# A change to a kernel

A Trainium2 kernel in raw Bass. Each change is traced through the code before it is run; then its result is given, and at the end why.

## The inputs

From the reference program:

~~~python
kernel_name = 'mk_xattn_ffn_d1_seqx_r4_7cc1a6'
~~~

The reference program's inputs, by name, type and shape:

~~~text
x: float32 [4, 1024, 256]
ctx_1024: float32 [4, 77, 256]
L0_xattn_w_q: float32 [256, 256]
L0_xattn_b_q: float32 [256]
L0_xattn_w_kv: float32 [512, 256]
L0_xattn_b_kv: float32 [512]
L0_xattn_w_out: float32 [256, 256]
L0_xattn_b_out: float32 [256]
L0_ffn_wg: float32 [256, 8]
L0_ffn_fc1_w: float32 [8, 1024, 256]
L0_ffn_fc1_b: float32 [8, 1024]
L0_ffn_fc2_w: float32 [8, 1024, 256]
L0_ffn_fc2_b: float32 [8, 256]
L0_ffn_ln_gamma: float32 [256]
L0_ffn_ln_beta: float32 [256]
~~~

## The kernel

This version passes the check below. Parts that the changes do not touch are left out, as marked.

~~~python
import concourse.bass as bass
from concourse import mybir
from contextlib import ExitStack
def xattn_moe_kernel(nc, x, ctxT, wqT, bq, wkT, bk, wvT, bv, woT, bo, wg, w1T, b1T, w2, b2, gamma, beta, out):
    f32, f32r, bf16, i32 = mybir.dt.float32, mybir.dt.float32r, mybir.dt.bfloat16, mybir.dt.int32
    ALU, ACT, AX = mybir.AluOpType, mybir.ActivationFunctionType, mybir.AxisListType.X
    ds = bass.ds
    P = 128
    N, D = x.shape
    NT = N // P
    DC = D // P
    _, NB, NK = ctxT.shape
    TPB = NT // NB
    NH, DH = 16, 16
    HH = NH // 2
    KC = HH // 2 * NK
    KH = HH * NK
    NJ = 5
    JW = 124
    JS = JW - 1
    VW = P + HH
    assert JS * (NJ - 1) + JW == KH
    NE, _, HID = w1T.shape
# ... lines 24 to 32 left out
    PAIRS = NT // 2
# ... lines 34 to 40 left out
    def wait(engine, sem, value):
        if not isinstance(value, int) or value > 0:
            engine.wait_ge(sem, value)
    def in_register(engine, value):
        return value if isinstance(value, int) else engine.snap(value)
    def within(t, n):
        return not isinstance(t, int) or 0 <= t < n
# ... lines 48 to 51 left out
    with root:
        def sb(name, shape, dt=f32, where=root):
            return where.enter_context(nc.sbuf_tensor(name, shape, dt))
        X = sb("X", [P, NT, D])
# ... lines 56 to 70 left out
        A = only_attn
        KH_hi = sb("KH_hi", [P, NB * 2 * KH], f32r, A)
        KH_lo = sb("KH_lo", [P, NB * 2 * KH], f32r, A)
        VB = sb("VB", [JW, NB * 2 * NJ * VW], f32, A)
        probs = sb("probs", [P, 2, 2 * KH], f32, A)
        probsT = sb("probsT", [JW, 2 * NJ, P], f32, A)
        wq_hi, wq_lo, wo_hi, wo_lo = (sb(n, [P, DC, D], f32r, A) for n in ("wq_hi", "wq_lo", "wo_hi", "wo_lo"))
        wg_sb = sb("wg_sb", [P, DC, P], f32, A)
        bq_sb, bk_sb = sb("bq_sb", [P, DC], f32, A), sb("bk_sb", [P, DC], f32, A)
        bv_sb, bo_sb = sb("bv_sb", [P, D], f32, A), sb("bo_sb", [P, D], f32, A)
        head_of_feature = sb("head_of_feature", [P, HH], f32, A)
        head_of_row = sb("head_of_row", [JW, NJ, HH], f32, A)
# ... lines 83 to 100 left out
        S = ExitStack()
        ctx_sb = sb("ctx_sb", [P, DC, NB * NK], f32, S)
        kT = sb("kT", [P, DC, NB * NK], f32, S)
        kT_hi, kT_lo = sb("kT_hi", [P, DC, NB * NK], f32r, S), sb("kT_lo", [P, DC, NB * NK], f32, S)
        v_sb = sb("v_sb", [NK, NB, D], f32, S)
        key_of_row = sb("key_of_row", [NK, HH, NK], f32, S)
        wq_sb, wk_sb, wv_sb, wo_sb = (sb(n, [P, DC, D], f32, S) for n in ("wq_sb", "wk_sb", "wv_sb", "wo_sb"))
# ... lines 108 to 136 left out
        w2_hi, w2_lo = sb("w2_hi", [P, 2, HJ, D], f32r, M), sb("w2_lo", [P, 2, HJ, D], f32r, M)
        b2_sb = sb("b2_sb", [P, NE, D], f32, M)
        xg = sb("xg", [P, 2, 2, D], f32, M)
# ... lines 140 to 142 left out
        y_sb = sb("y_sb", [P, 2, 2, D], f32, M)
# ... lines 144 to 149 left out
        res = sb("res", [P, NT, D], f32, C)
        z = sb("z", [P, NT, D], f32, C)
# ... lines 152 to 154 left out
        banks = root.enter_context(nc.psum_tensor("banks", [P, 8, 512], f32))
        PT, PV, TR, PJ = 4, 5, 6, 7
        QB, LB = 0, 1
        XT, YB = 4, 5
        for name in (
            "load_small load_wq load_wkv load_wo load_ctx load_wg load_b1 load_b2 load_gb load_w1 load_w2 trash_zeroed gates_stored "
            "cleared half_made ident_made masks_made wg_cleared zero_made v_ones_made k_lo_made route_consts "
            "rstd1_made x_biased rstd2_made xn1_centred xn2_centred xn2_made column_made b1_copied w_lo_made beta_added rstd3_made z_scaled "
            "kT_made xn1T_hi_made q_hi_made pT_made probs_made valsT_hi_made xn2T_made logits_made router_exp row_made "
            "xT_hi_made h_made y_scaled w_hi_made z_made "
            "kT_done v_done v_rows_done xn1T_done q_done scores_done pT_done pv_done valsT_done out_done "
            "xn2T_done logits_done counted placed rows_transposed fc1_done fc2_done "
            "kT_split v_made v_placed k_hi_made wq_split wo_split st1_made mv1_made var1_made xn1_made "
# ... lines 168 to 170 left out
        ).split():
            sems[name] = root.enter_context(nc.semaphore(name))
        def sem(name):
            return sems[name]
        def dma_sem(name):
            return root.enter_context(nc.semaphore(name))
        load_x = [dma_sem(f"load_x{i}") for i in range(4)]
        load_small, load_wq, load_wkv, load_wo = sem("load_small"), sem("load_wq"), sem("load_wkv"), sem("load_wo")
        load_ctx, load_wg, load_b1, load_b2 = sem("load_ctx"), sem("load_wg"), sem("load_b1"), sem("load_b2")
        load_gb, load_w1, load_w2 = sem("load_gb"), sem("load_w1"), sem("load_w2")
        xn_stored = [dma_sem(f"xn_stored{u}") for u in range(2)]
        gathered = [dma_sem(f"gathered{u}") for u in range(2)]
        scattered = [dma_sem(f"scattered{u}") for u in range(2)]
        load_gate = [dma_sem(f"load_gate{u}") for u in range(2)]
# ... lines 185 to 194 stand in the diff
            for i in (PAIRS - 2, PAIRS - 1, PAIRS):
                step(i, 0)
                step(i, 1)
            step(PAIRS + 1, 0)
        def expert_steps(engine, step):
            for c in range(SPE):
                step(0, c)
            with engine.Fori(0, 3) as g:
                for c in range(SPE, 3 * SPE):
                    step(g, c)
            for c in range(7 * SPE, NST + 3):
                step(0, c)
        def combine_steps(engine, step):
            for c in range(RING):
                step(0, c)
            with engine.Fori(1, NG // RING) as j:
                for c in range(RING):
                    step(j, c)
            for c in range(4):
                step(NG // RING, c)
        def batch_of(t):
            if isinstance(t, int):
                return t // TPB
            return nc.s_assert_within(t >> 3, 0, NB - 1,
                                      skip_runtime_bounds_check_because="t is a token tile of the loop, below 32")
        EARLY, LATE = slice(0, NT - 4), slice(NT - 4, NT)
        def within_st(g, c):
            return not isinstance(g, int) or 0 <= 10 * g + c < NST
# ... lines 223 to 228 left out
        def _(sp):
            sp.dma_start(ctx_sb[:], ctxT.rearrange("(c p) b k -> p c (b k)", p=P)).then_inc(load_ctx, 16)
            sp.dma_start(wk_sb[:], wkT.rearrange("(c p) o -> p c o", p=P)).then_inc(load_wkv, 16)
            sp.dma_start(X[:, 0:4, :], x_t[:, 0:4, :]).then_inc(load_x[0], 16)
            sp.dma_start(wv_sb[:], wvT.rearrange("(c p) o -> p c o", p=P)).then_inc(load_wkv, 16)
            sp.dma_start(wq_sb[:], wqT.rearrange("(c p) o -> p c o", p=P)).then_inc(load_wq, 16)
            for n, (a, b) in enumerate(((4, 12), (12, 22), (22, NT))):
                sp.dma_start(X[:, a:b, :], x_t[:, a:b, :]).then_inc(load_x[n + 1], 16)
            sp.dma_start(wo_sb[:], woT.rearrange("(c p) o -> p c o", p=P)).then_inc(load_wo, 16)
# ... lines 238 to 240 left out
            sp.dma_start(sum_rows[N:N + 4 * P, :].rearrange("(q p) d -> p q d", p=P),
                         zero_row[:].unsqueeze(1).to_broadcast([P, 4, D])).then_inc(sem("trash_zeroed"), 16)
            sp.dma_start(gamma_sb[:], row(gamma)).then_inc(load_gb, 16)
            sp.dma_start(beta_sb[:], row(beta)).then_inc(load_gb, 16)
            def store_xn(i, u):
                if within(2 * i + u - 3, NT):
                    sp.wait_ge(sem("xn2_made"), 2 * i + u - 2)
                    for rows in (xn_t, sum_t):
                        sp.dma_start(rows[:, ds(2 * i + u - 3, 1), :].rearrange("p a d -> p (a d)"),
                                     xn2[:, 1 - u, :]).then_inc(xn_stored[1 - u], 16)
            attention_steps(sp, store_xn)
            sp.wait_ge(sem("logits_made"), NT)
            sp.dma_start(b2_sb[:], b2.rearrange("(a e) d -> a e d", a=1).to_broadcast([P, NE, D])).then_inc(load_b2, 16)
# ... lines 254 to 262 left out
            for g in range(NG + 6):
                if within(g, NG):
                    c, t = g % RING, slice(g * GT, (g + 1) * GT)
                    wait(sp, load_res[c], 16 * (g // RING))
# ... lines 267 to 273 left out
        def _(pool):
            g = nc.gpsimd
            g.memset(ident[:], 0.0).then_inc(sem("cleared"), 1)
            g.memset(key_of_row[:], 0.0).then_inc(sem("cleared"), 1)
            g.memset(head_of_feature[:], 1.0).then_inc(sem("cleared"), 1)
            g.memset(head_of_row[:], 1.0).then_inc(sem("cleared"), 1)
            g.memset(minus_half[:], -0.5).then_inc(sem("half_made"), 1)
            pool.wait_ge(sem("cleared"), 4)
            g.affine_select(out=ident[:], in_=ident[:], compare_op=ALU.not_equal, fill=1.0, base=0,
                            pattern=[[-1, P]], channel_multiplier=1).then_inc(sem("ident_made"), 1)
            g.affine_select(out=key_of_row[:], in_=key_of_row[:], compare_op=ALU.not_equal, fill=1.0, base=0,
                            pattern=[[0, HH], [-1, NK]], channel_multiplier=1).then_inc(sem("masks_made"), 1)
            g.affine_select(out=head_of_feature[:], in_=head_of_feature[:], compare_op=ALU.is_ge, fill=0.0, base=0,
                            pattern=[[-DH, HH]], channel_multiplier=1).then_inc(sem("cleared"), 1)
            g.affine_select(out=head_of_row[:], in_=head_of_row[:], compare_op=ALU.is_ge, fill=0.0, base=0,
                            pattern=[[JS, NJ], [-NK, HH]], channel_multiplier=1).then_inc(sem("cleared"), 1)
            pool.wait_ge(sem("cleared"), 6)
            g.affine_select(out=head_of_feature[:], in_=head_of_feature[:], compare_op=ALU.is_ge, fill=0.0,
                            base=DH - 1, pattern=[[DH, HH]], channel_multiplier=-1).then_inc(sem("masks_made"), 1)
            g.affine_select(out=head_of_row[:], in_=head_of_row[:], compare_op=ALU.is_ge, fill=0.0,
                            base=NK - 1, pattern=[[-JS, NJ], [NK, HH]], channel_multiplier=-1).then_inc(sem("cleared"), 1)
            pool.wait_ge(sem("cleared"), 7)
            g.memset(head_of_row[0:1, 1:NJ, :], 0.0).then_inc(sem("masks_made"), 1)
            g.memset(wg_sb[:], 0.0).then_inc(sem("wg_cleared"), 1)
            g.memset(zero_row[:], 0.0).then_inc(sem("zero_made"), 1)
            pool.wait_ge(sem("masks_made"), 3)
            vb = VB[:].rearrange("r (b f j w) -> r (b f) j w", f=2, j=NJ, w=VW)
            for bf in range(2 * NB):
                g.tensor_copy(vb[:, bf, :, P:VW], head_of_row[:]).then_inc(sem("v_ones_made"), 1)
            def rstd_first(j):
# ... lines 304 to 317 stand in the diff
            pool.wait_ge(sem("cleared"), 9)
            g.affine_select(out=upper[:], in_=upper[:], compare_op=ALU.is_ge, fill=-1.0, base=0,
                            pattern=[[1, P]], channel_multiplier=-1).then_inc(sem("route_consts"), 1)
            g.memset(keep_going[:, :, 0:1], 0.0).then_inc(sem("route_consts"), 1)
            g.iota(iota_lo[:], pattern=[[1, P]], base=0, channel_multiplier=0,
# ... lines 323 to 331 left out
            g.iota(first_of[:], pattern=[[-1, NE]], base=NE, channel_multiplier=0,
                   allow_small_or_imprecise_dtypes=True).then_inc(sem("route_consts"), 1)
            def bias(j):
                if within(j, PAIRS):
                    pool.wait_ge(sem("xn1_made"), 2 * j + 2)
# ... lines 337 to 343 stand in the diff
                rows = X[:, ds(tile, 1), :].rearrange("p a d -> p (a d)")
                g.tensor_tensor(out, rows, mean.to_broadcast([P, D]), ALU.subtract).then_inc(sem(name), 1)
            def scale(out, rstd, name):
                g.tensor_tensor(out, out, rstd.to_broadcast([P, D]), ALU.mult).then_inc(sem(name), 1)
            def step(i, u):
                t = 2 * i + u
                if u == 1 and within(i + 2, PAIRS):
                    for w in range(2):
                        if w == 0:
                            pool.wait_ge(sem("xn1T_done"), i + 2)
                            pool.wait_ge(sem("rstd1_made"), i + 3)
                        centre(xn1[:, w, :], t + 3 + w, mv1[:, w, 0:1], "xn1_centred")
                    pool.wait_ge(sem("xn1_centred"), 2 * (i + 1))
                    for w in range(2):
                        scale(xn1[:, w, :], rstd1[:, w:w + 1], "xn1_made")
                if within(t - 2, NT):
                    pool.wait_ge(sem("var2_made"), t - 1)
                    g.tensor_tensor(rstd2[:, u:u + 1], var2[:, u:u + 1], minus_half[:, 0:1], ALU.pow)\
                        .then_inc(sem("rstd2_made"), 1)
                    wait(pool, sem("xn2T_done"), t - 3)
                    wait(pool, xn_stored[u], 32 * (i - 1))
                    centre(xn2[:, u, :], t - 2, mv2[:, u, 0:1], "xn2_centred")
                    pool.wait_ge(sem("rstd2_made"), t - 1)
                    pool.wait_ge(sem("xn2_centred"), t - 1)
                    scale(xn2[:, u, :], rstd2[:, u:u + 1], "xn2_made")
                if u == 0:
                    bias(i + 1)
                    rstd_first(i + 2)
            attention_steps(pool, step)
            def gather(st):
                if within(st, NST):
                    u = st % 2
                    wait(pool, sem("rows_transposed"), st - 1)
# ... lines 377 to 380 left out
            def gather_gates(st):
                if within(st, NST):
                    u, k = st % 2, st % (2 * SPE)
                    wait(pool, load_gate[u], 32 * (st // 2))
                    wait(pool, sem("y_scaled"), st + 1 - 2 * SPE)
# ... lines 386 to 389 left out
            def scatter(st):
                if within(st, NST):
                    u = st % 2
                    wait(pool, scattered[1 - u], 32 * ((st + 1) // 2))
                    pool.wait_ge(sem("y_scaled"), st + 1)
                    for q in range(2):
                        g.indirect_dma_start(sum_rows, bass.IndirectOffsetOnAxis(ap=slot_ids[:, st, 1, q:q + 1], axis=0),
                                             y_sb[:, u, q, :], None, bounds_check=N + 4 * P - 1, oob_is_err=False,
                                             compute_op=ALU.add).then_inc(scattered[u], 16)
            def split_quarter(e, n):
                par = e % 2
                wait(pool, sem("fc2_done"), SPE * (e - 1))
                wait(pool, load_w1 if n < 2 else load_w2, 16 * (e + 1))
# ... lines 403 to 406 left out
                g.tensor_tensor(lo, raw, hi.bitcast(f32), ALU.subtract).then_inc(sem("w_lo_made"), 1)
# ... lines 408 to 411 left out
            for k in range(NC // CH):
                pool.wait_ge(sem("onehot_made"), 2 * k + 1)
                wait(pool, sem("placed"), CH * (k - 1))
                g.tensor_tensor(oh_id[:, k % 2, :, 1, :], oh_hi[:, k % 2],
                                col_no[:, k * CH:(k + 1) * CH].unsqueeze(2).to_broadcast([P, CH, NS]), ALU.mult)\
                    .then_inc(sem("column_made"), 1)
            pool.wait_ge(sem("ids_made"), 1)
            for u in range(2):
                pool.wait_ge(xn_stored[u], 32 * PAIRS)
# ... lines 421 to 427 left out
            for st in range(NST + 2):
# ... lines 429 to 431 left out
                if st < NT:
                    g.tensor_tensor(X[:, st, :], X[:, st, :], beta_sb[:], ALU.add).then_inc(sem("beta_added"), 1)
# ... lines 434 to 436 left out
            def combine(j, c):
# ... lines 438 to 442 left out
                if within(s - 2, NG):
                    for q in range(GT):
                        pool.wait_ge(sem("z_made"), GT * (s - 2) + q + 1)
                        zt = z[:, ds((s - 2) * GT + q, 1), :].rearrange("p a d -> p (a d)")
                        g.tensor_tensor(zt, zt, gamma_sb[:], ALU.mult).then_inc(sem("z_scaled"), 1)
            combine_steps(pool, combine)
        @block.scalar
        def _(act):
            a = nc.scalar
            act.dma_start(bq_sb[:], bq).then_inc(load_small, 16)
            act.dma_start(bk_sb[:], bk).then_inc(load_small, 16)
            act.dma_start(bv_sb[:], row(bv)).then_inc(load_small, 16)
            act.dma_start(bo_sb[:], row(bo)).then_inc(load_small, 16)
            act.dma_start(b1_sb[:], b1T).then_inc(load_b1, 16)
            act.wait_ge(sem("wg_cleared"), 1)
            act.dma_start(wg_sb[:, :, 0:NE], wg.rearrange("(c p) e -> p c e", p=P)).then_inc(load_wg, 16)
            act.wait_ge(load_small, 16 * 4)
            for f in range(DC):
                act.wait_ge(sem("kT_done"), f + 1)
                a.activation(kT[:, f, :], banks[:, f, 0:NB * NK], ACT.Identity, bias=bk_sb[:, f:f + 1])\
                    .then_inc(sem("kT_made"), 1)
# ... lines 464 to 479 left out
            def step(i, u):
                t = 2 * i + u
                if isinstance(i, int) and i == PAIRS + 1:
                    router_exp(0, EARLY)
                def probs_transposed(n):
                    if within(t - 1, NT):
                        f, w = n // 2, (3, 2)[n % 2]
                        j0 = NJ * f + 3 * (n % 2)
                        act.wait_ge(sem("pT_done"), 4 * (t - 1) + n + 1)
                        a.activation(probsT[:, j0:j0 + w, :].rearrange("r j q -> r (j q)"),
                                     banks[0:JW, PT, 0:w * P], ACT.Copy).then_inc(sem("pT_made"), 1)
                def exp(f):
                    if within(t, NT):
                        act.wait_ge(sem("shifted"), 2 * t + f + 1)
                        e = probs[:, u, f * KH:(f + 1) * KH]
                        a.activation(e, e, ACT.Exp, scale=SCALE).then_inc(sem("probs_made"), 1)
                probs_transposed(0)
                if within(t - 2, NT):
                    act.wait_ge(sem("valsT_done"), t - 1)
                    a.activation(valsT_hi[:].rearrange("p c q -> p (c q)"), banks[:, TR, 0:256], ACT.Copy)\
                        .then_inc(sem("valsT_hi_made"), 1)
                probs_transposed(1)
                exp(0)
                if u == 0:
                    first_layernorm(i + 1)
                else:
                    queries(i + 1)
                probs_transposed(2)
                exp(1)
                probs_transposed(3)
                if within(t - 3, NT):
                    act.wait_ge(sem("xn2T_done"), t - 2)
                    a.activation(xn2T[:].rearrange("p c q -> p (c q)"), banks[:, TR, 256:512], ACT.Copy)\
                        .then_inc(sem("xn2T_made"), 1)
                    done = in_register(act, t - 2)
                    act.wait_ge(load_wg, 16)
                    act.wait_ge(sem("logits_done"), done)
                    a.activation(logits[:, ds(t - 3, 1), :].rearrange("p a e -> p (a e)"), banks[:, PJ, 256:256 + NE],
                                 ACT.Copy).then_inc(sem("logits_made"), 1)
            attention_steps(act, step)
            router_exp(1, LATE)
            def rows_of_chunk(k):
                act.wait_ge(sem("onehot_made"), 2 * k + 1)
                wait(act, sem("placed"), CH * (k - 1))
                a.activation(oh_id[:, k % 2, :, 0, :], oh_hi[:, k % 2], ACT.Copy, scale=my_row[:, 0:1])\
                    .then_inc(sem("row_made"), 1)
            def split_quarter(e, par, n):
                wait(act, sem("fc2_done"), SPE * (e - 1))
                wait(act, load_w1 if n < 2 else load_w2, 16 * (e + 1))
# ... lines 529 to 552 left out
            def expert_step(gq, c):
                rows_hi(gq, c + 1)
                if within_st(gq, c):
                    st = 10 * gq + c
                    for j in range(HJ):
                        if j % 2 == 0:
                            wait(act, sem("h_lo_made"), 4 * (st - 1) + j // 2 + 1)
# ... lines 560 to 579 left out
        def _(pe):
            t_ = nc.tensor
            def mm3(o, a_hi, a_lo, b_hi, b_lo, first, last):
                t_.matmul(o, a_hi, b_hi, start=first, stop=False)
                t_.matmul(o, a_hi, b_lo, start=False, stop=False)
                return t_.matmul(o, a_lo, b_hi, start=False, stop=last)
            pe.wait_ge(load_ctx, 16)
            pe.wait_ge(load_wkv, 32)
            for f in range(DC):
                for c in range(DC):
                    m = t_.matmul(banks[:, f, 0:NB * NK], wk_sb[:, c, f * P:(f + 1) * P], ctx_sb[:, c, :],
                                  start=(c == 0), stop=(c == DC - 1))
                m.then_inc(sem("kT_done"), 1)
            for b in range(NB):
                for c in range(DC):
# ... lines 595 to 611 stand in the diff
                    for v in range(2):
                        for c in range(DC):
                            m = t_.transpose(banks[:, LB, c * 256 + v * P:c * 256 + (v + 1) * P],
                                             xn1[:, v, c * P:(c + 1) * P], ident[:])
                    m.then_inc(sem("xn1T_done"), 1)
            def queries(j):
                if within(j, PAIRS):
                    pe.wait_ge(sem("xn1T_hi_made"), j + 1)
                    pe.wait_ge(sem("xn1T_lo_made"), j + 1)
                    for f in range(DC):
                        for c in range(DC):
                            fs = slice(f * P, (f + 1) * P)
# ... lines 624 to 639 stand in the diff
                        pe.wait_ge(sem("q_hi_made"), DC * (i + 1))
                        pe.wait_ge(sem("q_lo_made"), DC * (i + 1))
                        wait(pe, sem("shifted"), 2 * (t - 1) + f + 1)
                        if f == 0 and u == 1 and within(i + 1, PAIRS):
                            pe.wait_ge(sem("xn1T_hi_made"), i + 2)
                            pe.wait_ge(sem("xn1T_lo_made"), i + 2)
# ... lines 646 to 650 left out
                def transpose_probs(n):
                    if within(t - 1, NT):
# ... lines 653 to 655 left out
                        wait(pe, sem("pT_made"), 4 * (t - 1) + n)
                        for j in range(j0, j0 + w):
                            m = t_.transpose(banks[0:JW, PT, (j - j0) * P:(j - j0 + 1) * P],
                                             probs[:, 1 - u, f * KH + j * JS:f * KH + j * JS + JW], ident[:])
                        m.then_inc(sem("pT_done"), 1)
                def weigh_values(n):
                    if within(t - 1, NT):
# ... lines 663 to 665 left out
                        if n == 0:
                            wait(pe, sem("vals_made"), t - 1)
                        pe.wait_ge(sem("pT_made"), 4 * (t - 1) + n + 1)
                        for j in range(j0, j0 + w):
                            m = t_.matmul(banks[:, PV, f * VW:(f + 1) * VW], probsT[:, NJ * f + j, :],
                                          VB[:, ds(((2 * b + f) * NJ + j) * VW, VW)],
                                          start=(j == 0), stop=(j == NJ - 1))
# ... lines 673 to 676 left out
                if within(t - 2, NT):
                    pe.wait_ge(sem("vals_made"), t - 1)
                    wait(pe, sem("xn2T_made"), t - 3)
                    for c in range(DC):
                        m = t_.transpose(banks[:, TR, c * P:(c + 1) * P], vals[:, c * P:(c + 1) * P], ident[:])
# ... lines 682 to 685 left out
                if within(i + 1, PAIRS):
# ... lines 687 to 692 left out
                if within(t - 2, NT):
                    pe.wait_ge(sem("valsT_hi_made"), t - 1)
                    pe.wait_ge(sem("valsT_lo_made"), t - 1)
                    wait(pe, sem("logits_made"), t - 3)
                    for c in range(DC):
                        m = mm3(banks[:, PJ, 0:D], valsT_hi[:, c, :], valsT_lo[:, c, :], wo_hi[:, c, :], wo_lo[:, c, :],
# ... lines 699 to 702 left out
                if within(t - 3, NT):
# ... lines 704 to 707 left out
                    for c in range(DC):
                        m = t_.transpose(banks[:, TR, 256 + c * P:256 + (c + 1) * P],
# ... lines 710 to 712 left out
                if within(t - 3, NT):
                    pe.wait_ge(sem("xn2T_made"), t - 2)
                    if within(t - 2, NT):
                        pe.wait_ge(sem("x2_made"), t - 1)
                    for c in range(DC):
                        m = t_.matmul(banks[:, PJ, 256:256 + P], xn2T[:, c, :], wg_sb[:, c, :],
# ... lines 719 to 725 stand in the diff
            t_.matmul(banks[:, 0, :], ones_bf[:], flat, start=True, stop=True).then_inc(sem("counted"), 1)
            t_.matmul(banks[:, 1, :], upper[:], flat, start=True, stop=True).then_inc(sem("counted"), 1)
            for n in range(NC):
                k, w, c = n // CH, n // CH % 2, n % CH
                if c == 0:
                    pe.wait_ge(sem("onehot_made"), 2 * (k + 1))
                    pe.wait_ge(sem("row_made"), k + 1)
                    pe.wait_ge(sem("column_made"), k + 1)
                t_.matmul(banks[:, 2, 0:2 * NS], oh_lo[:, w, c, :], oh_id[:, w, c].rearrange("p a s -> p (a s)"),
                          start=(n == 0), stop=(n == NC - 1)).then_inc(sem("placed"), 1)
            def transpose_rows(gq, c):
                if within_st(gq, c):
# ... lines 738 to 740 left out
                    wait(pe, sem("xT_hi_made"), st)
                    wait(pe, sem("xT_lo_made"), st)
                    for q in range(2):
                        for k in range(DC):
                            m = t_.transpose(banks[:, XT, k * 256 + q * P:k * 256 + (q + 1) * P],
                                             xg[:, u, q, k * P:(k + 1) * P], ident[:])
                    m.then_inc(sem("rows_transposed"), 1)
            def fc1(gq, c):
                if within_st(gq, c):
# ... lines 750 to 755 left out
                    for j in range(HJ):
                        if j % 2 == 0:
                            wait(pe, sem("h_made"), HJ * (st - 1) + j + 2)
# ... lines 759 to 764 left out
            def fc2(gq, c):
                if within_st(gq, c):
# ... lines 767 to 770 left out
                    wait(pe, sem("y_made"), st - 1)
                    for q in range(2):
                        qs = slice(q * P, (q + 1) * P)
                        for j in range(HJ):
                            if q == 0 and j % 2 == 0:
                                pe.wait_ge(sem("h_lo_made"), 4 * st + j // 2 + 1)
                            m = mm3(banks[:, YB + u, q * D:(q + 1) * D], h_hi[:, u, j, qs], h_lo[:, u, j, qs],
# ... lines 778 to 783 left out
                fc2(gq, c - 1)
            expert_steps(pe, expert_step)
        @block.vector
        def _(dve):
            v = nc.vector
            def split(hi, lo, raw, name):
# ... lines 790 to 800 stand in the diff
                        v.bn_stats(st1[:, u, :], X[:, ds(2 * j + u, 1), :].rearrange("p a d -> p (a d)"))\
                            .then_inc(sem("st1_made"), 1)
            def aggregate(j):
                if within(j, PAIRS):
                    for u in range(2):
                        v.bn_aggr(mv1[:, u, :], st1[:, u, :]).then_inc(sem("mv1_made"), 1)
                    dve.wait_ge(sem("mv1_made"), 2 * j + 2)
                    wait(dve, sem("rstd1_made"), j)
                    v.tensor_scalar_add(var1[:], mv1[:, :, 1], EPS_LN).then_inc(sem("var1_made"), 1)
            def normalise_first(j):
                if within(j, PAIRS):
                    dve.wait_ge(sem("rstd1_made"), j + 1)
                    wait(dve, sem("xn1T_done"), j)
                    for u in range(2):
                        v.tensor_scalar(xn1[:, u, :], X[:, ds(2 * j + u, 1), :].rearrange("p a d -> p (a d)"),
                                        mv1[:, u, 0:1], rstd1[:, u:u + 1], ALU.subtract, ALU.mult)\
                            .then_inc(sem("xn1_made"), 1)
            def first_lo(j):
                if within(j, PAIRS):
                    dve.wait_ge(sem("xn1T_hi_made"), j + 1)
                    v.tensor_tensor(xn1T_lo[:].rearrange("p c t -> p (c t)"), banks[:, LB, :],
                                    xn1T_hi[:].rearrange("p c t -> p (c t)").bitcast(f32), ALU.subtract)\
                        .then_inc(sem("xn1T_lo_made"), 1)
            def queries_lo(j):
                if within(j, PAIRS):
                    for f in range(DC):
                        dve.wait_ge(sem("q_hi_made"), DC * (j + 1))
# ... lines 828 to 874 stand in the diff
                    dve.wait_ge(sem("pv_done"), t - 1)
                    pv = banks[:, PV, 0:2 * VW].rearrange("p (f w) -> p f w", w=VW)
                    v.reciprocal(rden[:], pv[:, :, P:VW]).then_inc(sem("rden_made"), 1)
                    dve.wait_ge(sem("rden_made"), t - 1)
                    v.tensor_tensor(vals[:].rearrange("p (f h d) -> p f h d", f=2, d=DH),
                                    pv[:, :, 0:P].rearrange("p f (h d) -> p f h d", d=DH),
                                    rden[:].unsqueeze(3).to_broadcast([P, 2, HH, DH]),
                                    ALU.mult).then_inc(sem("vals_made"), 1)
                def shift(f):
                    if within(t, NT):
                        s = banks[:, 2 * f:2 * f + 2, 0:KC].rearrange("p c (h k) -> p c h k", k=NK)
# ... lines 886 to 888 left out
                    if f == 1 and u == 0:
                        row_stats(i + 2)
                    if within(t, NT):
                        dve.wait_ge(sem("max_made"), 2 * t + f + 1)
                        wait(dve, sem("pT_made"), 4 * (t - 2) + 2 * f + 2)
                        v.tensor_tensor(probs[:, u, f * KH:(f + 1) * KH].rearrange("p (c h k) -> p c h k", c=2, k=NK),
                                        s, rowmax[:, f, :].rearrange("p (c h) -> p c h", c=2).unsqueeze(3)
                                        .to_broadcast([P, 2, HH // 2, NK]),
                                        ALU.subtract).then_inc(sem("shifted"), 1)
                shift(0)
                if within(t - 2, NT):
                    dve.wait_ge(sem("valsT_hi_made"), t - 1)
                    v.tensor_tensor(valsT_lo[:].rearrange("p c q -> p (c q)"), banks[:, TR, 0:256],
                                    valsT_hi[:].rearrange("p c q -> p (c q)").bitcast(f32), ALU.subtract)\
# ... lines 903 to 906 left out
                if within(t - 2, NT):
                    dve.wait_ge(sem("out_done"), t - 1)
                    dve.wait_ge(sem("x_biased"), t - 1)
                    if u == 0 and within(i + 2, PAIRS):
                        dve.wait_ge(sem("st1_made"), 2 * i + 6)
                    xt = X[:, ds(t - 2, 1), :].rearrange("p a d -> p (a d)")
                    v.tensor_tensor(xt, banks[:, PJ, 0:D], xt, ALU.add).then_inc(sem("x2_made"), 1)
                elif u == 0 and within(i + 2, PAIRS):
                    dve.wait_ge(sem("st1_made"), 2 * i + 6)
                if u == 0:
                    aggregate(i + 2)
                    first_lo(i + 1)
                if within(t - 2, NT):
                    dve.wait_ge(load_x[3], 16)
                    dve.wait_ge(sem("x2_made"), t - 1)
                    v.bn_stats(st2[:, u, :], xt).then_inc(sem("st2_made"), 1)
                    dve.wait_ge(load_x[3], 16)
                    dve.wait_ge(sem("st2_made"), t - 1)
# ... lines 925 to 931 stand in the diff
                ins.then_inc(sem("routed"), 1)
                dve.wait_ge(sem("routed"), done[0])
            def top_two(part, tiles):
                n = tiles.stop - tiles.start
                def over_e(x2):
                    return x2.unsqueeze(2).to_broadcast([P, n, NE])
# ... lines 938 to 940 left out
                v.tensor_tensor(sc, lg, over_e(tsum[:, tiles]), ALU.subtract).then_inc(sem("router_shifted"), 1)
                dve.wait_ge(sem("router_exp"), part + 1)
                then(v.tensor_reduce(tsum[:, tiles], sc, AX, ALU.add))
                then(v.reciprocal(trec[:, tiles], tsum[:, tiles]))
                then(v.tensor_tensor(sc2, sc, over_e(trec[:, tiles]), ALU.mult))
                for r in range(NR):
                    then(v.tensor_reduce(tmax[:, r, tiles], sc2, AX, ALU.max))
                    then(v.tensor_tensor(wh, sc2, over_e(tmax[:, r, tiles]), ALU.is_equal))
                    then(v.tensor_tensor(wh, wh, first_of[:].unsqueeze(1).to_broadcast([P, n, NE]), ALU.mult))
# ... lines 950 to 952 left out
                    if r == 0:
                        dve.wait_ge(sem("sel_made"), NR * part + 1)
                        then(v.scalar_tensor_tensor(sc2, sel[:, 0, tiles], -2.0, sc2, ALU.mult, ALU.add))
# ... lines 956 to 961 left out
            then(v.tensor_tensor_scan(scan_e[:].rearrange("p e c -> p (e c)"),
                                      keep_going[:].rearrange("p e c -> p (e c)"),
                                      count_e[:].rearrange("p e c -> p (e c)"), 0.0, ALU.mult, ALU.add))
            flat_place = place[:].rearrange("p r t e -> p (r t) e")
            then(v.tensor_tensor(flat_place, banks[:, 1, :].rearrange("p (c e) -> p c e", e=NE),
                                 scan_e[:].rearrange("p e c -> p c e"), ALU.add))
            then(v.tensor_tensor(flat_place, flat_place, sel[:].rearrange("p r t e -> p (r t) e"), ALU.mult))
            then(v.tensor_reduce(loc[:], flat_place, AX, ALU.add))
            then(v.tensor_scalar(kept[:], loc[:], float(CAP), None, ALU.is_le))
            pick = tpick[:].rearrange("p r t -> p (r t)")
            then(v.scalar_tensor_tensor(pos[:], pick, -float(CAP), loc[:], ALU.mult, ALU.add))
            then(v.tensor_scalar_add(pos[:], pos[:], float(NE * CAP - 1)))
            then(v.tensor_scalar(slot_lo[:], pos[:], -(P - 1) / 2.0, 1.0 / P, ALU.add, ALU.mult))
            then(v.tensor_copy(hi_i[:], slot_lo[:]))
            then(v.tensor_copy(slot_hi[:], hi_i[:]))
            then(v.scalar_tensor_tensor(slot_lo[:], slot_hi[:], -float(P), pos[:], ALU.mult, ALU.add))
            then(v.tensor_scalar_add(slot_hi[:], slot_hi[:], 1.0))
            then(v.tensor_tensor(slot_hi[:], slot_hi[:], kept[:], ALU.mult))
            then(v.tensor_scalar_add(slot_hi[:], slot_hi[:], -1.0))
            for k in range(NC // CH):
                w, cols = k % 2, slice(k * CH, (k + 1) * CH)
                wait(dve, sem("placed"), CH * (k - 1))
                v.tensor_tensor(oh_hi[:, w], iota_hi[:].unsqueeze(1).to_broadcast([P, CH, NS]),
                                slot_hi[:, cols].unsqueeze(2).to_broadcast([P, CH, NS]), ALU.is_equal)\
                    .then_inc(sem("onehot_made"), 1)
                v.tensor_tensor(oh_lo[:, w], iota_lo[:].unsqueeze(1).to_broadcast([P, CH, P]),
                                slot_lo[:, cols].unsqueeze(2).to_broadcast([P, CH, P]), ALU.is_equal)\
                    .then_inc(sem("onehot_made"), 1)
            then(v.tensor_tensor(tsum[:], tmax[:, 0, :], tmax[:, 1, :], ALU.add))
            then(v.tensor_scalar_max(tsum[:], tsum[:], EPS_GATE))
            then(v.reciprocal(trec[:], tsum[:]))
            then(v.tensor_tensor(gates[:], tmax[:], trec[:].unsqueeze(1).to_broadcast([P, NR, NT]), ALU.mult))
            gflat = gates[:].rearrange("p r t -> p (r t)")
            v.tensor_tensor(gflat, gflat, kept[:], ALU.mult).then_inc(sem("gates_made"), 1)
# ... lines 996 to 999 left out
            then(v.scalar_tensor_tensor(sid[:], empty[:], float(P), tab[:, 0:NS], ALU.mult, ALU.add))
            then(v.tensor_scalar(above[:], sid[:], float(N + P), -float(N), ALU.is_ge, ALU.mult))
            then(v.tensor_tensor(sid[:], sid[:], above[:], ALU.add))
            v.tensor_scalar(slot_ids[:, :, 0, :], sid[:].rearrange(pair, q=2), -float(P), 0.0, ALU.add, ALU.max)\
                .then_inc(sem("ids_made"), 1)
            then(v.scalar_tensor_tensor(above[:], empty[:], 0.0, trash[:].rearrange("p s q -> p (s q)"),
                                        ALU.is_equal, ALU.mult))
            v.scalar_tensor_tensor(slot_ids[:, :, 1, :], sid[:].rearrange(pair, q=2), -float(P),
                                   above[:].rearrange(pair, q=2), ALU.add, ALU.add).then_inc(sem("ids_made"), 1)
            dve.wait_ge(sem("ids_made"), 2)
            then(v.scalar_tensor_tensor(sid[:], tab[:, 0:NS], float(NC), empty[:], ALU.mult, ALU.add))
            v.tensor_scalar(slot_ids[:, :, 2, :], sid[:].rearrange(pair, q=2), -1.0, 0.0, ALU.add, ALU.max)\
# ... lines 1012 to 1021 left out
            def expert_step(gq, c):
                if within_st(gq, c - 2):
# ... lines 1024 to 1026 left out
                    wait(dve, scattered[u], 32 * (5 * gq + (c - 2) // 2))
                    v.tensor_tensor(y_sb[:, u], banks[:, YB + u, :].rearrange("p (q d) -> p q d", d=D),
                                    b2_sb[:, ds(e, 1), :].to_broadcast([P, 2, D]), ALU.add).then_inc(sem("y_made"), 1)
                rows_lo(gq, c + 1)
                if within_st(gq, c):
                    st, u = 10 * gq + c, c % 2
                    for n in range(HJ // 2):
# ... lines 1034 to 1036 left out
                        if n == 0:
                            wait(dve, sem("fc2_done"), st - 1)
                        v.tensor_copy(hi, raw).then_inc(sem("h_hi_made"), 1)
                        dve.wait_ge(sem("h_hi_made"), 4 * st + n + 1)
                        v.tensor_tensor(lo, raw, hi.bitcast(f32), ALU.subtract).then_inc(sem("h_lo_made"), 1)
            expert_steps(dve, expert_step)
            dve.wait_ge(sem("beta_added"), NT)
            def combine(j, c):
# ... lines 1045 to 1050 left out
                if within(s - 1, NG):
                    r = (c - 1) % RING
                    dve.wait_ge(sem("rstd3_made"), s)
                    v.scalar_tensor_tensor(nmr_d[:, r, :], mv_d[:, r, :, 0], -1.0, rstd_d[:, r, :],
                                           ALU.mult, ALU.mult).then_inc(sem("nmr_made"), 1)
                if within(s, NG):
                    dve.wait_ge(sem("st3_made"), GT * (s + 1))
                if within(s - 4, NG):
                    t = ds((s - 4) * GT, GT)
                    dve.wait_ge(sem("z_scaled"), GT * (s - 3))
                    v.tensor_tensor(z[:, t, :], z[:, t, :], X[:, t, :], ALU.add).then_inc(sem("out_made"), 1)
# ... lines 1062 to 1109 left out
~~~

## The check

Each version is built for the chip and then run in the instruction-level simulator with its race detector on. The run must end, and the outputs must be finite and agree with the reference within bounds. A version can fail by a data race, a semaphore race, a deadlock, NaN or inf, wrong values, a read of memory that it has not written, or a refusal by the build. The simulator fills memory that was never written with NaN and refuses most reads of bytes that still belong to an earlier tile.

## Change 1, to the kernel above

~~~diff
--- before.py
+++ after.py
@@ -185,10 +185,12 @@
         load_res = [dma_sem(f"load_res{u}") for u in range(RING)]
         stored = dma_sem("stored")
         block = root.enter_context(nc.Block())
-        def attention_steps(engine, step):
+        def attention_steps(engine, step, spread=None):
             for i in (0, 1, 2):
-                step(i, 0)
-                step(i, 1)
+                for u in (0, 1):
+                    step(i, u)
+                    if spread is not None and 2 * i + u < NB - 1:
+                        spread(2 * i + u + 1)
             with engine.Fori(3, PAIRS - 2) as i:
                 step(i, 0)
                 step(i, 1)
@@ -304,14 +306,18 @@
                 if within(j, PAIRS):
                     pool.wait_ge(sem("var1_made"), j + 1)
                     g.tensor_tensor(rstd1[:], var1[:], minus_half[:, 0:2], ALU.pow).then_inc(sem("rstd1_made"), 1)
-            rstd_first(0)
-            pool.wait_ge(sem("kT_split"), 2 * DC)
-            for f in range(DC):
-                for b in range(NB):
+            def spread_lo(b):
+                for f in range(DC):
                     g.tensor_tensor(KH_lo[:, (b * 2 + f) * KH:(b * 2 + f + 1) * KH].rearrange("p (h k) -> p h k", k=NK),
                                     kT_lo[:, f, b * NK:(b + 1) * NK].unsqueeze(1).to_broadcast([P, HH, NK]),
                                     head_of_feature[:].unsqueeze(2).to_broadcast([P, HH, NK]),
                                     ALU.mult).then_inc(sem("k_lo_made"), 1)
+            rstd_first(0)
+            pool.wait_ge(sem("kT_split"), 2 * DC)
+            spread_lo(0)
+            rstd_first(1)
+            for b in range(1, NB):
+                spread_lo(b)
             g.memset(ones_bf[:], 1.0).then_inc(sem("route_consts"), 1)
             g.memset(upper[:], 0.0).then_inc(sem("cleared"), 1)
             g.memset(keep_going[:], 1.0).then_inc(sem("cleared"), 1)
@@ -337,7 +343,6 @@
                     for v in range(2):
                         xt = X[:, ds(2 * j + v, 1), :].rearrange("p a d -> p (a d)")
                         g.tensor_tensor(xt, xt, bo_sb[:], ALU.add).then_inc(sem("x_biased"), 1)
-            rstd_first(1)
             pool.wait_ge(load_small, 16 * 4)
             bias(0)
             def centre(out, tile, mean, name):
@@ -595,17 +600,15 @@
                     m = t_.matmul(banks[0:NK, 2 + b // 2, (b % 2) * D:(b % 2 + 1) * D],
                                   ctx_sb[:, c, b * NK:(b + 1) * NK], wv_sb[:, c, :], start=(c == 0), stop=(c == DC - 1))
                 m.then_inc(sem("v_done"), 1)
-            pe.wait_ge(sem("masks_made"), 3)
-            rows = key_of_row[:].rearrange("k h r -> k (h r)")
-            for n in range(NB * NJ):
-                b, j = divmod(n, NJ)
-                if j == 0:
-                    pe.wait_ge(sem("v_made"), b + 1)
-                wait(pe, sem("v_placed"), n - 3)
-                t_.matmul(banks[0:JW, 4 + n % 4, 0:D], rows[:, j * JS:j * JS + JW], v_sb[:, b, :],
-                          start=True, stop=True).then_inc(sem("v_rows_done"), 1)
-            pe.wait_ge(sem("v_placed"), NB * NJ)
-            pe.wait_ge(sem("ident_made"), 1)
+            def spread(b, banks_of):
+                pe.wait_ge(sem("masks_made"), 3)
+                pe.wait_ge(sem("v_made"), b + 1)
+                rows = key_of_row[:].rearrange("k h r -> k (h r)")
+                for j in range(NJ):
+                    n = b * NJ + j
+                    wait(pe, sem("v_placed"), n + 1 - len(banks_of))
+                    t_.matmul(banks[0:JW, banks_of[n % len(banks_of)], 0:D], rows[:, j * JS:j * JS + JW], v_sb[:, b, :],
+                              start=True, stop=True).then_inc(sem("v_rows_done"), 1)
             def first_layernorm(j):
                 if within(j, PAIRS):
                     pe.wait_ge(sem("xn1_made"), 2 * j + 2)
@@ -624,16 +627,28 @@
                             m = mm3(banks[:, QB, f * 256:(f + 1) * 256], wq_hi[:, c, fs], wq_lo[:, c, fs],
                                     xn1T_hi[:, c, :], xn1T_lo[:, c, :], c == 0, c == DC - 1)
                     m.then_inc(sem("q_done"), 1)
+            pe.wait_ge(sem("ident_made"), 1)
+            pe.wait_ge(sem("kT_made"), DC)
             first_layernorm(0)
             pe.wait_ge(sem("wq_split"), 2)
             queries(0)
-            pe.wait_ge(sem("k_hi_made"), 2 * NB)
-            pe.wait_ge(sem("k_lo_made"), 2 * NB)
-            pe.wait_ge(sem("wo_split"), 2)
-            pe.wait_ge(load_wg, 16)
-            pe.wait_ge(sem("v_ones_made"), 2 * NB)
+            spread(0, (4, 5))
+            pe.wait_ge(sem("v_made"), NB)
+            pe.wait_ge(sem("k_hi_made"), 2)
+            pe.wait_ge(sem("k_lo_made"), 2)
             def step(i, u):
                 t = 2 * i + u
+                if isinstance(i, int) and t == 1:
+                    pe.wait_ge(sem("v_placed"), NJ)
+                    pe.wait_ge(sem("v_ones_made"), 2 * NB)
+                if isinstance(i, int) and t == 2:
+                    pe.wait_ge(sem("wo_split"), 2)
+                    pe.wait_ge(sem("v_placed"), NB * NJ)
+                if isinstance(i, int) and t == 3:
+                    pe.wait_ge(load_wg, 16)
+                if isinstance(i, int) and t == 5:
+                    pe.wait_ge(sem("k_hi_made"), 2 * NB)
+                    pe.wait_ge(sem("k_lo_made"), 2 * NB)
                 def scores(f):
                     if within(t, NT):
                         b = batch_of(t)
@@ -719,7 +734,11 @@
                                       start=(c == 0), stop=(c == DC - 1))
                     m.then_inc(sem("logits_done"), 1)
                 weigh_values(3)
-            attention_steps(pe, step)
+            def spread_rest(b):
+                if b == 1:
+                    for n in range(1, NB):
+                        spread(n, (TR, PJ))
+            attention_steps(pe, step, spread_rest)
             pe.wait_ge(sem("route_consts"), 9)
             pe.wait_ge(sem("sel_made"), 2 * NR)
             flat = sel[:].rearrange("p r t e -> p (r t e)")
@@ -790,11 +809,6 @@
                 v.tensor_copy(hi[:], raw[:]).then_inc(sem(name), 1)
                 dve.wait_ge(sem(name), 1)
                 v.tensor_tensor(lo[:], raw[:], hi[:].bitcast(f32), ALU.subtract).then_inc(sem(name), 1)
-            def stats_first(j):
-                if within(j, PAIRS):
-                    row_stats(j)
-                    dve.wait_ge(sem("st1_made"), 2 * j + 2)
-                    aggregate(j)
             def row_stats(j):
                 if within(j, PAIRS):
                     for u in range(2):
@@ -828,47 +842,52 @@
                         v.scalar_tensor_tensor(q_lo[:, f, :], banks[:, QB, f * 256:(f + 1) * 256], bq_sb[:, f:f + 1],
                                                q_hi[:, f, :].bitcast(f32), ALU.add, ALU.subtract)\
                             .then_inc(sem("q_lo_made"), 1)
-            dve.wait_ge(load_small, 64)
-            for f in range(DC):
-                dve.wait_ge(sem("kT_made"), f + 1)
-                v.tensor_copy(kT_hi[:, f, :], kT[:, f, :]).then_inc(sem("kT_split"), 1)
-            for f in range(DC):
-                dve.wait_ge(sem("kT_split"), DC)
-                v.tensor_tensor(kT_lo[:, f, :], kT[:, f, :], kT_hi[:, f, :].bitcast(f32), ALU.subtract)\
-                    .then_inc(sem("kT_split"), 1)
-            for b in range(NB):
-                dve.wait_ge(sem("v_done"), 2 * (b // 2) + 2)
-                v.tensor_tensor(v_sb[:, b, :], banks[0:NK, 2 + b // 2, (b % 2) * D:(b % 2 + 1) * D], bv_sb[0:NK, :],
-                                ALU.add).then_inc(sem("v_made"), 1)
-            dve.wait_ge(load_x[0], 16)
-            stats_first(0)
-            normalise_first(0)
-            stats_first(1)
-            dve.wait_ge(load_wq, 16)
-            split(wq_hi, wq_lo, wq_sb, "wq_split")
-            dve.wait_ge(sem("masks_made"), 3)
-            for n in range(NB * NJ):
-                b, j = divmod(n, NJ)
-                dve.wait_ge(sem("v_rows_done"), n + 1)
-                v.tensor_tensor(VB[:].rearrange("r (b f j w) -> r b f j w", b=NB, f=2, j=NJ)[:, b, :, j, 0:P]
-                                .rearrange("r f (h d) -> r f h d", d=DH),
-                                banks[0:JW, 4 + n % 4, 0:D].rearrange("r (f h d) -> r f h d", f=2, d=DH),
-                                head_of_row[:, j, :].unsqueeze(1).unsqueeze(3).to_broadcast([JW, 2, HH, DH]),
-                                ALU.mult).then_inc(sem("v_placed"), 1)
-            first_lo(0)
-            for f in range(DC):
-                for b in range(NB):
+            def spread_values(b):
+                dve.wait_ge(sem("masks_made"), 3)
+                for j in range(NJ):
+                    n = b * NJ + j
+                    dve.wait_ge(sem("v_rows_done"), n + 1)
+                    v.tensor_tensor(VB[:].rearrange("r (b f j w) -> r b f j w", b=NB, f=2, j=NJ)[:, b, :, j, 0:P]
+                                    .rearrange("r f (h d) -> r f h d", d=DH),
+                                    banks[0:JW, (4, 5)[n % 2] if b == 0 else (TR, PJ)[n % 2], 0:D]
+                                    .rearrange("r (f h d) -> r f h d", f=2, d=DH),
+                                    head_of_row[:, j, :].unsqueeze(1).unsqueeze(3).to_broadcast([JW, 2, HH, DH]),
+                                    ALU.mult).then_inc(sem("v_placed"), 1)
+            def spread_keys(b):
+                for f in range(DC):
                     v.tensor_tensor(KH_hi[:, (b * 2 + f) * KH:(b * 2 + f + 1) * KH].rearrange("p (h k) -> p h k", k=NK),
                                     kT_hi[:, f, b * NK:(b + 1) * NK].bitcast(f32).unsqueeze(1)
                                     .to_broadcast([P, HH, NK]),
                                     head_of_feature[:].unsqueeze(2).to_broadcast([P, HH, NK]),
                                     ALU.mult).then_inc(sem("k_hi_made"), 1)
+            for f in range(DC):
+                dve.wait_ge(sem("kT_made"), f + 1)
+                v.tensor_copy(kT_hi[:, f, :], kT[:, f, :]).then_inc(sem("kT_split"), 1)
+            dve.wait_ge(load_x[0], 16)
+            row_stats(0)
+            dve.wait_ge(sem("st1_made"), 2)
+            aggregate(0)
+            for f in range(DC):
+                dve.wait_ge(sem("kT_split"), DC)
+                v.tensor_tensor(kT_lo[:, f, :], kT[:, f, :], kT_hi[:, f, :].bitcast(f32), ALU.subtract)\
+                    .then_inc(sem("kT_split"), 1)
+            normalise_first(0)
+            dve.wait_ge(load_wq, 16)
+            split(wq_hi, wq_lo, wq_sb, "wq_split")
+            dve.wait_ge(sem("masks_made"), 3)
+            spread_keys(0)
+            first_lo(0)
+            dve.wait_ge(load_small, 64)
+            for b in range(NB):
+                dve.wait_ge(sem("v_done"), 2 * (b // 2) + 2)
+                v.tensor_tensor(v_sb[:, b, :], banks[0:NK, 2 + b // 2, (b % 2) * D:(b % 2 + 1) * D], bv_sb[0:NK, :],
+                                ALU.add).then_inc(sem("v_made"), 1)
             queries_lo(0)
+            spread_values(0)
+            row_stats(1)
+            dve.wait_ge(sem("st1_made"), 4)
+            aggregate(1)
             normalise_first(1)
-            dve.wait_ge(load_wo, 16)
-            split(wo_hi, wo_lo, wo_sb, "wo_split")
-            for n in range(1, 4):
-                dve.wait_ge(load_x[n], 16)
             def step(i, u):
                 t = 2 * i + u
                 if within(t - 2, NT):
@@ -925,7 +944,16 @@
                     v.bn_aggr(mv2[:, u, :], st2[:, u, :]).then_inc(sem("mv2_made"), 1)
                     dve.wait_ge(sem("mv2_made"), t - 1)
                     v.tensor_scalar_add(var2[:, u:u + 1], mv2[:, u, 1:2], EPS_LN).then_inc(sem("var2_made"), 1)
-            attention_steps(dve, step)
+            def spread_rest(b):
+                if b == 1:
+                    for n in range(1, NB):
+                        spread_values(n)
+                    dve.wait_ge(load_wo, 16)
+                    split(wo_hi, wo_lo, wo_sb, "wo_split")
+                    for n in range(1, 4):
+                        dve.wait_ge(load_x[n], 16)
+                spread_keys(b)
+            attention_steps(dve, step, spread_rest)
             done = [0]
             def then(ins):
                 done[0] += 1
~~~

### Trace

1. Hunks in order.
 - `attention_steps` gains `spread=None`, called after static steps t = 0, 1, 2 with b = 1, 2, 3. NB is 4, since `t >> 3` is bounded by NB - 1 and t is below 32.
 - Pool: `spread_lo(b)` writes KH_lo. `rstd_first(1)` moves between `spread_lo(0)` and `spread_lo(1..3)`, and its old place is removed.
 - PE setup: `spread(b, banks_of)` replaces the loop of 20 matmuls. Banks become (4, 5) for b = 0 and (TR, PJ) = (6, 7) otherwise. Semaphores are masks_made, v_placed, v_made, v_rows_done.
 - PE pre-loop waits are thinned; several move into `step` at t = 1, 2, 3, 5.
 - PE `spread_rest` runs b = 1..3 after step 0.
 - DVE: `stats_first` is removed. The setup is reordered and split into `spread_values` and `spread_keys`. The waits on load_wo and load_x[1..3] leave the setup.
 - DVE `spread_rest` holds the remaining values, the wo split, the load_x waits, and `spread_keys(b)`.

2. Driver. The loop `for i in (0, 1, 2): for u in (0, 1): step(i, u)` gives t = 0..5. The callback runs after t = 0 (b = 1), t = 1 (b = 2) and t = 2 (b = 3). SP, Pool and ACT pass no callback, so their step sequence is the old one. `in_register` and `ds` are untouched.

3. Pool. Can `rstd_first(1)` block `spread_lo`? It waits for var1_made at 2, which DVE raises in `aggregate(1)`. DVE reaches that after `spread_values(0)`, which needs v_rows_done 5 from PE's `spread(0)`. PE reaches `spread(0)` after `queries(0)`, which needs xn1T halves and wq_split 2. None of these needs KH_lo beyond batch 0. PE's own `k_lo_made` 2 comes from `spread_lo(0)`, issued before `rstd_first(1)`. However, v_ones_made precedes all of this in Pool's program. No cycle forms there.

4. DVE `aggregate(1)` has `wait(dve, sem("rstd1_made"), 1)`, met by `rstd_first(0)`, which needs only var1_made 1 from `aggregate(0)`. `normalise_first(1)` waits for rstd1_made 2 and xn1T_done 1, and PE issued `first_layernorm(0)` earlier. These close.

5. PE banks before the loop. `first_layernorm(0)` writes bank LB = 1, and kT used banks 0 and 1. The new line `pe.wait_ge(sem("kT_made"), DC)` covers ACT's reads of both. Scores use banks 0..3, as `shift` reads `banks[:, 2 * f:2 * f + 2, 0:KC]`. V products in banks 2 and 3 are read by DVE before v_made 4, and PE waits `v_made` NB. QB's reads by DVE end with q_lo_made, awaited for t = 0 by `pe.wait_ge(sem("q_lo_made"), DC * (i + 1))`. The order holds.

6. V spreading, run by hand. b = 0: n = 0..4 use banks 4, 5, 4, 5, 4; wait value is n + 1 - 2 = n - 1, so n = 2 waits 1, meaning n = 0 was placed. DVE reads `(4, 5)[n % 2]`, the same bank. b = 1: n = 5 uses PJ and waits 4, n = 6 uses TR and waits 5, n = 7 uses PJ and waits 6, meaning n = 5 was placed. The last, n = 19, waits 18. Banks 4 and 5 are PT and PV, first touched at t = 1 (`within(t - 1, NT)`), behind `v_placed` 5. TR and PJ are first touched at t = 2, behind `v_placed` 20. No bank is shared by two engines at once here.

7. Does `spread_rest` deadlock? PE issues its 15 matmuls after step 0, and DVE consumes after its step 0. DVE's step 0 needs scores from PE's step 0, which PE issued earlier. PE's step 1 scores may wait for `shifted` 1 and 2, from DVE's step 0. At t = 2 PE waits wo_split 2, which DVE raises between its steps 0 and 1, needing only a DMA. At t = 5 PE waits k_hi_made 8; DVE's `spread_keys(3)` follows its step 2, which needs PE's steps up to 2 only. KH of batch 1 is first read at t = 8. The chain moves forward.

8. `load_small` 64 moved below `first_lo(0)`. Readers of its data are bv_sb in the v_made loop and bq_sb in `queries_lo(0)`, both after the wait. kT takes its bias on ACT, which has its own `act.wait_ge(load_small, 16 * 4)`.

9. Removed from the DVE setup: `for n in range(1, 4): dve.wait_ge(load_x[n], 16)`. It formerly stood before every step. It now stands in `spread_rest(1)`, after step (0, 0). Does step (0, 0) read X tiles past 3?
 - `load_x[0]` covers tiles 0..3; `load_x[1]` covers tiles 4..11 (`(4, 12)`).
 - In `shift(f)`: `if f == 1 and u == 0: row_stats(i + 2)`. At i = 0 this is `row_stats(2)`.
 - `row_stats` executes `v.bn_stats(st1[:, u, :], X[:, ds(2 * j + u, 1), :]...)`, so j = 2 reads tiles 4 and 5. The function holds no wait.
 - Further in step (0, 0), `elif u == 0 and within(i + 2, PAIRS): dve.wait_ge(sem("st1_made"), 6)` and `aggregate(2)` confirm that these statistics are produced in this step.
 - `dve.wait_ge(load_x[3], 16)` in the step sits under `within(t - 2, NT)`, false at t = 0.

10. Could some other wait order the load of tiles 4..11 ahead of that read? On SP, `load_wq` is issued before load_x[1], and DVE's waits so far are load_x[0], load_wq and load_small. The wait for load_wo, issued after load_x[1], is also in `spread_rest`; and the Trainium skill's DMA page states that completion is not FIFO per issuing engine. Through PE: its waits before the step-0 scores are ident, kT_made, xn1, wq_split, v_made, k_hi, k_lo, q; none follows load_x[1]. Printed Pool lines wait on no load_x. Lines 886 to 888 and ACT's 464 to 479 are left out; the three lines in `shift` must at least hold the max reduction that raises max_made and its wait on scores, and no printed line supplies load_x[1].

11. Follow-on: Pool's step (0, 1) runs `centre(xn1[:, w, :], 4 + w, ...)`, reading tiles 4 and 5 behind rstd1_made 3, which derives from `aggregate(2)` on DVE before the load_x wait. That read is equally unordered. If the DMA is actually late, bn_stats would read bytes that the load has not written, but the unordered write and read exist on every schedule.

12. Staging tiles in stack S (v_sb, kT_hi, wo_sb) now live into the first steps. Part of what is allocated over them stands in lines 108 to 136, left out; nothing rests on that.

13. Weighing: banks, counts and waits of the V and K spreading close. The load wait moved one step too late is met in the first loop step and is independent of timing. The forecast is a data race between the load_x[1] DMA write of X tiles 4 and 5 and DVE's `row_stats(2)`; a read of memory that it has not written would be its late-DMA form and ranks second.

Verdict before the run: it fails with a data race (chance of passing: 8 in 100).

### Result

The version failed with a data race.

~~~text
RaceCondition: Single-core race (core 0)
READ(X) without proper synchronization with prior op WRITE(X) that updates load_x1 to 16, but this READ only waited on load_x1 >= 0. The prior op is SDMA packets on HWDGE queue of SP (qSPDynamicHW) engines 0,1,2,3,4,5,6,7,8,9,10,11,12,13,14,15 (#5 on engine 0).
Prior Instruction I-57 :  SP DMACopy out=[dt.float32@X_set+1024:[[8192, 128], [256, 8], [1, 256]]] in=[dt.float32@in_x_set+131072:[[256, 128], [32768, 8], [1, 256]]] queue=qSPDynamicHW mode=Copy oob_is_err=True cce_op=AluOpType.bypass single_packet=False ant_dge_precooked=True  update:S[load_x1]+=16
Current Instruction I-7048 : DVE BNStats out=[dt.float32@st1_set:[[12, 128], [1, 6]]] in=[dt.float32@X_set+1024:[[8192, 128], [1, 256]]]  update:S[st1_made]++1
~~~

## Trying a fix

Step 9 found this: SP's I-57 loads `X` from element 1024, tile 4, and DVE's BNStats I-7048 reads tile 4 having waited only on load_x1 >= 0. A `load_x[1]` wait must precede step (0, 0); after `normalise_first(1)` it also covers the Pool read of step 11.

~~~diff
--- before.py
+++ after.py
@@ -889,4 +889,5 @@
             aggregate(1)
             normalise_first(1)
+            dve.wait_ge(load_x[1], 16)
             def step(i, u):
                 t = 2 * i + u
~~~

The full count of `load_x[1]` now precedes `row_stats(2)`, and Pool's `centre` on tiles 4 and 5 follows through `aggregate(2)` and `rstd1_made`. Tiles 6 onwards are first read after `spread_rest(1)`, which waits for the other loads. The new wait needs only a DMA that SP issues without waiting, so no deadlock arises. What remains is a second fault that the first one hid, perhaps in left-out lines or in the memory laid over stack `S`. Chance of passing: 86 in 100.

The patched version passed the check.

The pass confirms that the missing wait was the fault and that no second one was hidden in what the check exercises; the patched version was not run on a chip. The patch cures the race. The sentence of the try that the wait must precede `step(0, 0)` is stricter than needed: it must precede `row_stats(2)`, which `shift(1)` calls in that step. The wait as placed also holds `shift(0)` back, which does not read those tiles; a wait directly before `row_stats(2)` would order the same reads, Pool's included, without that. The n = 1 wait left in `spread_rest` is now redundant on DVE, and harmless.

## Why change 1 failed

The rule comes from the Trainium skill's DMA page, and the message shows the case: of the values of a DMA's own semaphore, only the full increment, here 16, shows that its data has landed. Before the change, `for n in range(1, 4): dve.wait_ge(load_x[n], 16)` stood in the DVE setup, ahead of every step, and ordered `row_stats(2)` and the later statistics after their loads. The statistics of tiles 0 to 3 rest on `load_x[0]`, whose wait the change kept.

A chip would be exposed too, since nothing but timing keeps DVE from reading old bytes; how often it would do so was not measured.

The trace in hindsight. The forecast was right, by the real cause. Step 9 decided it; step 10 excluded another ordering.

Step 12 is true of the three tiles it names: v_sb, kT_hi and wo_sb are in S and are still read after `step(0, 0)`. The same holds for key_of_row, which PE reads there.

Step 7 says that wo_split 2 needs only a DMA. In DVE's program it also follows `step(0, 0)` and `spread_values(1)` to `spread_values(3)`, which wait for PE's v_rows_done. PE issues those matmuls before its t = 2, so the conclusion that no cycle forms holds.

Step 10's list of PE's waits is incomplete: it omits load_ctx, load_wkv, masks_made and v_placed, but none of these follows load_x[1] either. Steps 10 and 12 touch left-out lines: step 12 rests nothing on them, and the message settles what step 10 could not see there. The pass of the patched version settles, for the simulator, the doubts over banks, v_placed counts and the stack S overlay, since those parts are unchanged there.

To carry over. When a wait on a staged load is moved from before a software-pipelined loop into it, list the tiles that each earlier step reads, those read ahead included (here `row_stats(i + 2)` at i = 0). Check for each that a wait for the full count of its load still comes before the read, on the reading engine or on one that it waits for.
